# A change to a kernel

A Trainium2 kernel in raw Bass. Each change is traced through the code before it is run; then its result is given, and at the end why.

## The inputs

From the reference program:

~~~python
kernel_name = 'mk_gnn_ffn_d2_gnn_r64_843c2a'
~~~

The reference program's inputs, by name, type and shape:

~~~text
x: float32 [10000, 512]
src: int32 [5000]
dst: int32 [5000]
edge_attr_8: float32 [5000, 8]
L0_gnn_gamma: float32 [3, 512]
L0_gnn_beta: float32 [3, 512]
L0_gnn_W: float32 [3, 512, 512]
L0_gnn_b: float32 [3, 512]
L0_ffn_W_router: float32 [512, 32]
L0_ffn_b_router: float32 [32]
L0_ffn_W_up: float32 [8, 512, 1365]
L0_ffn_b_up: float32 [8, 1365]
L0_ffn_W_down: float32 [32, 1365, 512]
L0_ffn_b_down: float32 [32, 512]
L1_gnn_Wq: float32 [512, 512]
L1_gnn_bq: float32 [512]
L1_gnn_Wk: float32 [512, 512]
L1_gnn_bk: float32 [512]
L1_gnn_Wv: float32 [512, 512]
L1_gnn_bv: float32 [512]
L1_gnn_Wo: float32 [512, 512]
L1_gnn_bo: float32 [512]
L1_ffn_router_w: float32 [512, 8]
L1_ffn_w1: float32 [8, 512, 32]
L1_ffn_b1: float32 [8, 32]
L1_ffn_w2: float32 [8, 32, 512]
L1_ffn_b2: float32 [8, 512]
~~~

## The kernel

This version passes the check below. Parts that the changes do not touch are left out, as marked.

~~~python
from contextlib import ExitStack
import concourse.bass as bass
from concourse import mybir
F32 = mybir.dt.float32
BF16 = mybir.dt.bfloat16
I32 = mybir.dt.int32
U32 = mybir.dt.uint32
F32R = mybir.dt.float32r
ALU = mybir.AluOpType
ACT = mybir.ActivationFunctionType
AX = mybir.AxisListType
P = 128
# ... lines 13 to 24 left out
    def sb(self, name, shape, dt=F32):
        return self.stack.enter_context(self.nc.sbuf_tensor(f"{self.name}_{name}", shape, dt))
    def ps(self, name, shape, dt=F32):
        return self.stack.enter_context(self.nc.psum_tensor(f"{self.name}_{name}", shape, dt))
    def sem(self, name):
        self.used.append(self.nc.alloc_semaphore(f"{self.name}_{name}"))
        return self.used[-1]
    def sems(self, name, n):
        return [self.sem(f"{name}{i}") for i in range(n)]
    def block(self):
        return self.stack.enter_context(self.nc.Block())
class Chain:
    def __init__(self, eng, sem, per_tile=0):
        self.eng, self.sem, self.per_tile, self.base, self.n = eng, sem, per_tile, 0, 0
    def at(self, t):
        self.base, self.n = t * self.per_tile, 0
    def __call__(self, ins):
        self.go(ins)
        self.wait(self.n)
    def go(self, ins):
        self.n += 1
        ins.then_inc(self.sem, 1)
    def wait(self, n):
        self.eng.wait_ge(self.sem, self.base + n)
    def end(self):
        assert self.n == self.per_tile, (self.n, self.per_tile)
def tiles(eng, n, stages, ring=2):
    most = max(lag for lag, _ in stages)
    start = -(-(most + ring) // ring) * ring
    stop = start + max(0, (n - 1 - start) // ring) * ring
    def step(s, r):
        for lag, f in stages:
            if not isinstance(s, int) or 0 <= s - lag < n:
                f(s - lag, (r - lag) % ring)
    for s in range(start):
        step(s, s)
    if stop > start:
        with eng.Fori(start // ring, stop // ring) as i:
            for r in range(ring):
                step(i * ring + r, r)
    for s in range(max(start, stop), n + most):
        step(s, s)
def at_least(eng, sem, t, back, scale=1):
    if not isinstance(t, int) or t - back >= 0:
        eng.wait_ge(sem, (t - back + 1) * scale)
def landed(eng, sems, t, j, ring, back=0):
    if not isinstance(t, int) or t - back * ring >= 0:
        eng.wait_ge(sems[j], (t - j + (1 - back) * ring) * (16 // ring))
def landed_n(eng, sems, t, j, ring, n, back=0):
    if not isinstance(t, int) or t - back * ring >= 0:
        eng.wait_ge(sems[j], (t - j + (1 - back) * ring) * (16 * n // ring))
def pair_landed(eng, sems, t, j, n, back=0):
# ... lines 77 to 79 left out
def layer_norm(v, chain, x, st, mv, rows, waited):
    chain(v.bn_stats(st[0:rows, :], x))
    v.sem_inc(waited, 1)
    chain(v.bn_aggr(mv[0:rows, 0:2], st[0:rows, :]))
    chain(v.tensor_scalar(mv[0:rows, 2:3], mv[0:rows, 1:2], EPS, None, ALU.add))
# ... lines 85 to 87 left out
    g.ident = top.sb("ident", [P, P])
    g.ones = top.sb("ones", [P, P])
    g.onesb = top.sb("onesb", [P, P], BF16)
    g.before = top.sb("before", [P, P])
    g.upto = top.sb("upto", [P, P], BF16)
    g.after = top.sb("after", [P, P])
    g.count = top.sb("count", [P, P])
    g.pidx = top.sb("pidx", [P, 1])
    g.minus_half = top.sb("minus_half", [P, 64])
# ... lines 97 to 119 left out
def index_tables(nc, g, place, recD, recS, edge0, src, dst, attr):
    ET, EP, NH, PAD, ZERO, N = g.ET, g.EP, g.NH, g.PAD, g.ZERO, g.N
    E = src.shape[0]
    FULL = E // ET
# ... lines 124 to 141 left out
        pick = ph.sb("pick", [NH, 2, 2, P])
# ... lines 143 to 145 left out
        earlier = ph.sb("earlier", [P, ET, 2])
        place_f = ph.sb("place_f", [P, 2, ET])
        deg = ph.sb("deg", [P, 2, ET])
        norm = ph.sb("norm", [P, 2, ET])
        psH = ph.ps("psH", [P, 2, 512])
        psL = ph.ps("psL", [P, 4, 512])
        psN = ph.ps("psN", [P, 512])
        keyed, padded, loaded, hot, summed, counted, totals, firsts, based, turned = (
            ph.sem(n) for n in ("keyed", "padded", "loaded", "hot", "summed", "counted", "totals", "firsts", "based", "turned"))
        picked, looked, look_step, degrees, norms, setup = (
            ph.sem(n) for n in ("picked", "looked", "look_step", "degrees", "norms", "setup"))
# ... lines 157 to 249 left out
            def take(t, j):
                at_least(v, looked, t, 0)
                chain.at(t)
                at_least(v, look_step, t, 1, 5)
                chain.go(v.tensor_tensor(prod[:, 0:3, :], psL[:, j, 0:3 * P].rearrange("p (c l) -> p c l", l=P),
                                         is_lo[:, 0, t, :].unsqueeze(1).to_broadcast([P, 3, P]), ALU.mult))
                chain.go(v.tensor_tensor(prod[:, 3:5, :], psL[:, 2 + j, 0:2 * P].rearrange("p (c l) -> p c l", l=P),
                                         is_lo[:, 1, t, :].unsqueeze(1).to_broadcast([P, 2, P]), ALU.mult))
                for n in range(2):
                    chain.go(v.scalar_tensor_tensor(same[:, n, :],
                                                    row[:, n, :].rearrange("p (q t) -> p t q", t=ET)[:, t, :],
                                                    keyf[:, n, bass.ds(t, 1)], g.after[:, :], ALU.is_equal, ALU.mult,
                                                    accum_out=earlier[:, t, n:n + 1]))
                chain.wait(2)
                chain.go(v.tensor_reduce(look[:, t, :], prod[:, :, :], AX.X, ALU.add))
                chain.end()
# ... lines 266 to 287 left out
def gcn_tables(nc, g, top):
    ET, EP = g.ET, g.EP
# ... lines 290 to 300 left out
        parts = ph.sb("parts", [1, 2, EP], F32R)
        turned = ph.sb("turned", [ET, 2, P])
        psT = ph.ps("psT", [P, 512])
        loaded, transposed, copied, stored, rows, step_done, one, scanned, high, split, placed = (
            ph.sem(n) for n in ("loaded", "transposed", "copied", "stored", "rows", "step", "one", "scanned", "high",
                                "split", "placed"))
# ... lines 307 to 360 left out
    D, NT, ET, R = g.D, g.NT, g.ET, 8
    assert NT in (2 * ET - 1, 2 * ET)
    with Phase(nc, "stats") as ph:
        xt = ph.sb("xt", [P, R, D])
        xn = ph.sb("xn", [P, R, D])
        xsq = ph.sb("xsq", [P, R, D])
        st = ph.sb("st", [P, R, 6])
        mv = ph.sb("mv", [P, R, 3])
        rstd = ph.sb("rstd", [P, R])
# ... lines 370 to 374 left out
        loaded, stored = ph.sems("loaded", R), ph.sems("stored", R // 2)
        cleared, stat_step, rooted, normed, squared, summed, all_summed, headed, staged, waited = (
            ph.sem(n) for n in ("cleared", "stat_step", "rooted", "normed", "squared", "summed", "all_summed", "headed",
                                "staged", "waited"))
# ... lines 379 to 401 left out
            def norm(t, j):
                r = node_rows(g, t)
                at_least(v, rooted, t, 0)
                at_least(v, summed, t, R)
                v.tensor_scalar(xn[0:r, j, :], xt[0:r, j, :], mv[0:r, j, 0:1], rstd[0:r, j:j + 1],
                                ALU.subtract, ALU.mult).then_inc(normed, 1)
# ... lines 408 to 457 left out
    D, ET, N, R = g.D, g.ET, g.N, 4
    C = D // P
    with Phase(nc, f"gcn{layer}") as ph:
        wt = ph.sb("wt", [P, C, D])
# ... lines 462 to 468 left out
        bias = ph.sb("bias", [P, D])
# ... lines 470 to 476 left out
        idx = ph.sb("idx", [P, R, 1], I32)
        xt = ph.sb("xt", [P, R, D])
        xn = ph.sb("xn", [P, R, D]) if first else xt
        st = ph.sb("st", [P, R, 6])
        mv = ph.sb("mv", [P, R, 3])
        rstd = ph.sb("rstd", [P, R])
# ... lines 483 to 490 left out
        psS = ph.ps("psS", [P, 512])
# ... lines 492 to 494 left out
        landed_x, stored = ph.sems("gathered", R), ph.sems("stored", R)
        weights, summed, moments, rooted_c, scaled, projected_c, ready, prep, vrow = (
            ph.sem(n) for n in ("weights", "summed", "moments", "rooted_c", "scaled", "projected_c", "ready", "prep", "vrow"))
        staged, stat_step, rooted, normed, aggregated, carried, wstaged, projected, rectified, differed, squared, \
            added = (ph.sem(n) for n in ("staged", "stat_step", "rooted", "normed", "aggregated", "carried", "wstaged",
                                              "projected", "rectified", "differed", "squared", "added"))
        high, low, vparts, w_high = ph.sem("high"), ph.sem("low"), ph.sem("vparts"), ph.sem("w_high")
        zeroed, zero_stored, waited = ph.sem("zeroed"), ph.sem("zero_stored"), ph.sem("waited")
# ... lines 503 to 660 left out
            def norm(s, j):
                at_least(v, rooted, s, 0)
                at_least(v, aggregated, s, R)
                v.tensor_scalar(xn[:, j, :], xt[:, j, :], mv[:, j, 0:1], rstd[:, j:j + 1],
                                ALU.subtract, ALU.mult).then_inc(normed, 1)
# ... lines 666 to 686 left out
def route(nc, g, x, W_router, b_router, probs):
    D, NT, N, R = g.D, g.NT, g.N, 4
    C = D // P
    X = W_router.shape[1]
    TT = probs.shape[1]
# ... lines 692 to 694 left out
        idx = ph.sb("idx", [P, R, 1], I32)
        xt = ph.sb("xt", [P, R, D])
        gt = ph.sb("gt", [P, R, D])
        xn = ph.sb("xn", [P, R, D])
        xT = ph.sb("xT", [P, R, D])
        st = ph.sb("st", [P, R, 6])
        mv = ph.sb("mv", [P, R, 3])
        rstd = ph.sb("rstd", [P, R])
        most = ph.sb("most", [P, TT])
        whole = ph.sb("whole", [P, TT])
        psT = ph.ps("psT", [P, 2, 512])
        psR = ph.ps("psR", [P, 2, 512])
        loaded, gathered, stored, nstored = (ph.sems(n, R) for n in ("loaded", "gathered", "stored", "nstored"))
        weights, staged, mixed, stat_step, rooted, normed, turned, copied, routed, taken, waited = (
            ph.sem(n) for n in ("weights", "staged", "mixed", "stat_step", "rooted", "normed", "turned", "copied",
                                "routed", "taken", "waited"))
# ... lines 711 to 766 left out
            def copy(t, j):
                r = node_rows(g, t)
                at_least(act, normed, t, 0)
                act.dma_start(g.xn[bass.ds(t * P, r), :], xn[0:r, j, :]).then_inc(nstored[j], 16)
                at_least(act, turned, t, 0)
                at_least(act, routed, t, R)
                act.copy(xT[:, j, :], psT[:, j % 2, :]).then_inc(copied, 1)
# ... lines 774 to 781 left out
            def mix(t, j):
                landed(v, loaded, t, j, R)
                landed(v, gathered, t, j, R)
                at_least(v, rooted, t, R)
                v.tensor_tensor(xt[:, j, :], xt[:, j, :], gt[:, j, :], ALU.add).then_inc(mixed, 1)
                at_least(v, mixed, t, 0)
                chain.at(t)
                layer_norm(v, chain, xt[:, j, :], st[:, j, :], mv[:, j, :], P, waited)
                chain.end()
            def norm(t, j):
                at_least(v, rooted, t, 0)
                at_least(v, turned, t, R)
                landed(v, nstored, t, j, R, 1)
                v.tensor_scalar(xn[:, j, :], xt[:, j, :], mv[:, j, 0:1], rstd[:, j:j + 1],
                                ALU.subtract, ALU.mult).then_inc(normed, 1)
            def take(t, j):
                at_least(v, routed, t, 0)
                if isinstance(t, int) and t == 0:
                    v.wait_ge(weights, 32)
                v.tensor_tensor(probs[:, t, :], psR[:, j % 2, 0:X], br[:, :], ALU.add).then_inc(taken, 1)
# ... lines 802 to 813 left out
def choose(nc, g, probs, K, upto_tile, in_tile):
    TT, X = probs.shape[1], probs.shape[2]
    Q = P // X
    J = TT // Q
# ... lines 818 to 820 left out
    with Phase(nc, "choose") as ph:
        turned = ph.sb("turned", [P, J, P])
        count = ph.sb("count", [P, 1])
# ... lines 824 to 830 left out
        both = ph.sb("both", [P, 2])
# ... lines 832 to 835 left out
        rank = ph.sb("rank", [P, TT, X])
# ... lines 837 to 843 left out
        summed, summed_sb, prefixed, marked, marks_pe, marks_sb, stored, final = (
# ... lines 845 to 965 left out
def slot_rows(nc, g, K, upto_tile, in_tile, tile_of, rest, row):
    X, TT = upto_tile.shape[1], upto_tile.shape[2]
    Q = tile_of.shape[1]
    S = K // Q
    with Phase(nc, "slots") as ph:
# ... lines 971 to 975 left out
        begun, found_step = ph.sem("begun"), ph.sem("found_step")
        block = ph.block()
        @block.gpsimd
        def _(pool):
            begin = Chain(pool, begun)
# ... lines 981 to 995 left out
def experts(nc, g, K, tile_of, rest, row, W_up, b_up, W_down, b_down):
    D, R, Q, X = g.D, 4, tile_of.shape[1], tile_of.shape[2]
    C = D // P
    GR = X // W_up.shape[0]
    F = W_up.shape[2]
    S = K // Q
    M = -(-F // P)
    FULL = F // P
# ... lines 1004 to 1014 left out
    with Phase(nc, "experts") as ph:
# ... lines 1016 to 1034 left out
        hid = ph.sb("hid", [P, 4, K])
        hid_hi = ph.sb("hid_hi", [P, M, K], F32R)
        hid_lo = ph.sb("hid_lo", [P, M, K], F32R)
        psT = ph.ps("psT", [P, 2, 512])
        psU = ph.ps("psU", [P, U, 512])
        psO = ph.ps("psO", [P, Q, 512])
# ... lines 1041 to 1043 left out
        staged, located, turned, x_high, x_low, up_high, up_low, dn_high, dn_low, upped, activated = (
            ph.sem(n) for n in ("staged", "located", "turned", "x_high", "x_low", "up_high", "up_low", "dn_high",
                                "dn_low", "upped", "activated"))
        hid_low, downed, out_step, waited = (ph.sem(n) for n in ("hid_low", "downed", "out_step", "waited"))
        block = ph.block()
        @block.sync
        def _(sp):
# ... lines 1051 to 1056 left out
            def load(e, j):
# ... lines 1058 to 1064 left out
                for k in range(B):
# ... lines 1066 to 1068 left out
                    whole = [m for m in batch[k] if m < FULL]
# ... lines 1070 to 1109 left out
        def _(pe):
            def turn(e, j, q):
# ... lines 1112 to 1153 left out
        def _(act):
# ... lines 1155 to 1172 left out
            def activate(e, j):
                for m in range(M):
# ... lines 1175 to 1180 left out
                    act.activation(hid_hi[0:width[m], m, :], psU[0:width[m], m % U, 0:K], ACT.Silu,
                                   bias=bup[0:width[m], bass.ds(e // GR, 1), m])
                    act.activation(hid[0:width[m], n, :], psU[0:width[m], m % U, 0:K], ACT.Silu,
                                   bias=bup[0:width[m], bass.ds(e // GR, 1), m]).then_inc(activated, 1)
# ... lines 1185 to 1241 left out
def attention_scores(nc, g, H, Wqkv, bqkv, score, value):
    D, ET = g.D, g.ET
    C, R, DK = D // P, 2, g.D // H
    with Phase(nc, "score") as ph:
# ... lines 1246 to 1249 left out
        bias = ph.sb("bias", [P, 3, D])
        idx = ph.sb("idx", [P, R, 2], I32)
        xt = ph.sb("xt", [P, R, 2, D])
        xn = ph.sb("xn", [P, R, 2, D])
        x_hi = ph.sb("x_hi", [P, R, 2, D], F32R)
        x_lo = ph.sb("x_lo", [P, R, 2, D], F32R)
        st = ph.sb("st", [P, R, 2, 6])
        mv = ph.sb("mv", [P, R, 2, 2])
        ve = ph.sb("ve", [P, R, 2])
        rstd = ph.sb("rstd", [P, R, 2])
# ... lines 1260 to 1262 left out
        psT = ph.ps("psT", [P, 2, 512])
        psP = ph.ps("psP", [P, 6, 512])
        gathered = ph.sems("gathered", R)
        weights, staged, stat_step, rooted, normed, turned, high, low, projected, score_step, waited = (
            ph.sem(n) for n in ("weights", "staged", "stat_step", "rooted", "normed", "turned", "high", "low",
                                "projected", "score_step", "waited"))
# ... lines 1269 to 1282 left out
        def _(pool):
            pool.wait_ge(edges, 16)
            def gather(t, j):
# ... lines 1286 to 1294 left out
            def root(t, j):
# ... lines 1296 to 1300 left out
        def _(pe):
# ... lines 1302 to 1304 left out
            def turn(t, j):
# ... lines 1306 to 1326 left out
        def _(act):
# ... lines 1328 to 1332 left out
            def heighten(t, j):
                at_least(act, projected, t, 2, 3)
                at_least(act, turned, t, 0, 2)
                act.copy(x_hi[:, j, :, :], psT[:, :, :]).then_inc(high, 1)
            tiles(act, ET, [(0, heighten)], R)
        @block.vector
        def _(v):
            v.wait_ge(weights, 96)
            v.wait_ge(edges, 16)
            for n in range(3):
                v.wait_ge(w_high, n + 1)
                ins = v.tensor_tensor(w_lo[:, n, :, :], raw[:, n * C:(n + 1) * C, :], w_hi[:, n, :, :], ALU.subtract)
# ... lines 1345 to 1347 left out
            def stats(t, j):
# ... lines 1349 to 1353 left out
                for n in range(2):
                    v.sem_inc(waited, 1)
# ... lines 1356 to 1358 left out
            def norm(t, j):
                at_least(v, rooted, t, 0)
                at_least(v, turned, t, R, 2)
                for n in range(2):
                    ins = v.tensor_scalar(xn[:, j, n, :], xt[:, j, n, :], mv[:, j, n, 0:1], rstd[:, j, n:n + 1],
                                          ALU.subtract, ALU.mult)
                ins.then_inc(normed, 1)
            def lower(t, j):
                at_least(v, high, t, 0)
                v.tensor_tensor(x_lo[:, j, :, :], psT[:, :, :], x_hi[:, j, :, :], ALU.subtract).then_inc(low, 1)
            def take(t, j):
                scores.at(t)
                if isinstance(t, int) and t == 0:
                    v.wait_ge(w_low, 1)
                v.wait_ge(projected, 3 * t + 1)
                scores(v.tensor_tensor(q[:, :], psP[:, j * 3, :], bias[:, 0, :], ALU.add))
                v.wait_ge(projected, 3 * t + 2)
                scores(v.tensor_tensor(k[:, :], psP[:, j * 3 + 1, :], bias[:, 1, :], ALU.add))
                scores(v.tensor_tensor(q[:, :], q[:, :], k[:, :], ALU.mult))
                scores(v.tensor_reduce(dots[:, :], q[:, :].rearrange("p (h d) -> p h d", h=H), AX.X, ALU.add))
                scores(v.tensor_scalar(dots[:, :], dots[:, :], float(DK) ** -0.5, None, ALU.mult))
                scores(v.tensor_tensor(score[:, t, :], dots[:, :], g.edgeS[:, t, 4:12], ALU.add))
                v.wait_ge(projected, 3 * t + 3)
                scores(v.tensor_tensor(value[:, t, :], psP[:, j * 3 + 2, :], bias[:, 2, :], ALU.add))
                scores.end()
            tiles(v, ET, [(4, take), (2, lower), (1, norm), (0, stats)], R)
def attention_weights(nc, g, H, score):
    ET, EP = g.ET, g.EP
    G = 4
    BIG = 1e30
    with Phase(nc, "weigh") as ph:
# ... lines 1390 to 1395 left out
        psT = ph.ps("psT", [P, 2, 512])
        psB = ph.ps("psB", [P, 2, 512])
        inverse = ph.sb("inverse", [P, ET * H])
        turned, copied, shifted, raised, step_done, totalled, back, keys = (
            ph.sem(n) for n in ("turned", "copied", "shifted", "raised", "step", "totalled", "back", "keys"))
# ... lines 1401 to 1403 left out
        def _(sp):
            sp.dma_start(key[:, :], g.rowsS.partition_broadcast(H)).then_inc(keys, 16)
        @block.tensor
        def _(pe):
            for k in range(ET // G):
                if k >= 2:
                    pe.wait_ge(copied, k - 1)
                for m in range(G):
                    mm = pe.transpose(psT[0:H, k % 2, m * P:(m + 1) * P], score[:, k * G + m, :], g.ident[:, :])
                mm.then_inc(turned, 1)
# ... lines 1414 to 1419 left out
        def _(act):
            for k in range(ET // G):
                act.wait_ge(turned, k + 1)
                act.copy(a[:, k * 512:(k + 1) * 512], psT[0:H, k % 2, :]).then_inc(copied, 1)
# ... lines 1424 to 1426 left out
        def _(v):
# ... lines 1428 to 1431 left out
            step(v.tensor_tensor(goes_on[:, 1:EP], key[:, 1:EP], key[:, 0:EP - 1], ALU.is_equal))
            step(v.tensor_scalar(bar[:, 0:EP], goes_on[:, :], -1.0, BIG, ALU.add, ALU.mult))
            before, behind = bar[:, 0:EP], bar[:, 1:EP + 1]
            v.wait_ge(copied, ET // G)
            step(v.tensor_tensor_scan(b[:, :], before, a[:, :], -BIG, ALU.add, ALU.max))
            step(v.tensor_tensor_scan(c[:, ::-1], behind[:, ::-1], b[:, ::-1], -BIG, ALU.add, ALU.max))
            step(v.tensor_tensor(a[:, :], a[:, :], c[:, :], ALU.subtract))
            v.sem_inc(shifted, 1)
# ... lines 1440 to 1442 left out
            v.sem_inc(totalled, 1)
# ... lines 1444 to 1446 left out
def attention_rows(nc, g, H, Wo, bo, weight, value):
    D, ET, R = g.D, g.ET, 4
    C = D // P
    with Phase(nc, "mixv") as ph:
        wt = ph.sb("wt", [P, C, D])
# ... lines 1452 to 1456 left out
        bias = ph.sb("bias", [P, D])
# ... lines 1458 to 1465 left out
        stored = ph.sems("stored", R)
        weights, zeroed, zero_stored, weighted, aggregated, carried, projected, biased = (
            ph.sem(n) for n in ("weights", "zeroed", "zero_stored", "weighted", "aggregated", "carried", "projected",
                                "biased"))
        keys, linked, high, low, w_high, w_low = (
            ph.sem(n) for n in ("keys", "linked", "high", "low", "w_high", "w_low"))
# ... lines 1472 to 1475 left out
        def _(sp):
            sp.dma_start(wt[:, :, :], Wo.rearrange("(c p) n -> p c n", p=P)).then_inc(weights, 16)
            sp.dma_start(bias[:, :], bo.partition_broadcast(P)).then_inc(weights, 16)
            sp.dma_start(key[:, 0:ET, :].rearrange("p t l -> p (t l)"), g.rowsS.partition_broadcast(P)).then_inc(keys, 16)
            sp.wait_ge(weights, 32)
            sp.dma_start(g.attn[g.ZERO:g.ZERO + 1, :], bias[0:1, :]).then_inc(zero_stored, 16)
            def store(s, j):
                at_least(sp, biased, s, 0)
                sp.dma_start(g.attn[bass.ds(tile(s) * P, P), :], row[:, j, :]).then_inc(stored[j], 16)
            tiles(sp, ET, [(0, store)], R)
            for j in range(R):
                sp.wait_ge(stored[j], 16 * (ET // R))
# ... lines 1488 to 1492 left out
        def _(pe):
# ... lines 1494 to 1500 left out
            def project(s, j):
                if isinstance(s, int) and s == 0:
# ... lines 1503 to 1512 left out
        def _(act):
            act.wait_ge(weights, 32)
            act.copy(w_hi[:, :, :], wt[:, :, :]).then_inc(w_high, 1)
            def heighten(s, j):
                at_least(act, carried, s, 0, C)
                at_least(act, projected, s, R)
                act.copy(agg_hi[:, j, :, :], agg[:, j, :, :]).then_inc(high, 1)
            tiles(act, ET, [(0, heighten)], R)
        @block.vector
        def _(v):
# ... lines 1523 to 1525 left out
            v.wait_ge(weights, 32)
            v.wait_ge(w_high, 1)
            v.tensor_tensor(w_lo[:, :, :], wt[:, :, :], w_hi[:, :, :], ALU.subtract).then_inc(w_low, 1)
            v.wait_ge(keys, 16)
            def weigh(s, j):
                at_least(v, aggregated, s, R)
                v.tensor_scalar(same[:, j, :], key[:, tile(s), :], g.edgeS[:, tile(s), 0:1], None, ALU.is_equal)
                v.tensor_tensor(wv[:, j, :].rearrange("p (h d) -> p h d", h=H),
                                value[:, tile(s), :].rearrange("p (h d) -> p h d", h=H),
                                weight[:, tile(s), :].unsqueeze(2).to_broadcast([P, H, D // H]), ALU.mult)\
                    .then_inc(weighted, 1)
            def compare(s, j):
                at_least(v, carried, s, R, C)
                v.tensor_scalar(link[:, j, :], key[:, tile(s), :], key[:, tile(s) + 1, 0:1], None, ALU.is_equal)\
                    .then_inc(linked, 1)
            def carry(s, j):
                at_least(v, aggregated, s, 0)
                at_least(v, carried, s, 1, C)
                at_least(v, linked, s, 0)
                at_least(v, low, s, R)
                for h in range(C):
                    of = zero[:, 0:1] if isinstance(s, int) and s == 0 else agg[:, (j - 1) % R, h, 0:1]
                    v.scalar_tensor_tensor(agg[:, j, h, :], link[:, j, :], of, psA[:, j, h * P:(h + 1) * P],
                                           ALU.mult, ALU.add).then_inc(carried, 1)
            def lower(s, j):
                at_least(v, high, s, 0)
                v.tensor_tensor(agg_lo[:, j, :, :], agg[:, j, :, :], agg_hi[:, j, :, :], ALU.subtract).then_inc(low, 1)
            def add_bias(s, j):
                at_least(v, projected, s, 0)
                landed(v, stored, s, j, R, 1)
# ... lines 1556 to 1567 stand in the diff
        w2t = ph.sb("w2t", [P, HC, D])
# ... lines 1569 to 1623 stand in the diff
                sp.dma_start(xt[0:r, j, :], g.x[bass.ds(t * P, r), :]).then_inc(loaded[j], 16)
# ... lines 1625 to 1656 stand in the diff
            def turn(t, j):
# ... lines 1658 to 1779 stand in the diff
    E = src.shape[0]
    g.EP = -(-E // P) * P
    g.ET = g.EP // P
    g.NT = -(-g.N // P)
    g.NH = g.NT + 1
    g.PAD = g.NH * P - 1
    g.ZERO = g.EP
    def scratch(name, shape):
        return nc.dram_tensor(name, shape, F32, kind="Internal").ap()
    g.recD = scratch("recD", [g.EP + 1, 4])
    g.recS = scratch("recS", [g.EP + 1, 12])
    g.rowsD = scratch("rowsD", [2, g.EP])
    g.rowsS = scratch("rowsS", [g.EP])
    g.attn = scratch("attn", [g.EP + 1, g.D])
    g.conv = [scratch(f"conv{n}", [g.EP + 1, g.D]) for n in range(3)]
    g.x = scratch("x1", [g.N, g.D])
    g.xn = scratch("xn", [g.N, g.D])
    g.marks = scratch("marks", [-(-g.NT // 16) * 16 * 32, 2, P])
    with Phase(nc, "all") as top:
        constants(nc, g, top)
        g.node_row = top.sb("node_row", [P, 2, g.NH], I32)
        with Phase(nc, "gnn0") as mid:
            total = mid.sb("total", [P, g.D])
            square = mid.sb("square", [P, g.D])
            with Phase(nc, "records") as sub:
                place = sub.sb("place", [P, 2, g.ET], I32)
# ... lines 1806 to 1815 left out
        X = w["L0_ffn_W_router"].shape[1]
        Q = P // X
        TT = -(-g.NT // (4 * Q)) * 4 * Q
        K = g.N // X
        with Phase(nc, "ffn0") as mid:
            parts = -(-K // P)
            tile_of, rest, row = (mid.sb(n, [P, parts, X]) for n in ("tile_of", "rest", "row"))
# ... lines 1823 to 1838 left out
        cap = -(-g.N * 5 // 16)
        cap = max(1, min(-(-cap // 128) * 128, g.N))
        top_two(nc, g, out, w["L1_ffn_router_w"], w["L1_ffn_w1"], w["L1_ffn_b1"], w["L1_ffn_w2"], w["L1_ffn_b2"], cap)
# ... lines 1842 to 1859 left out
~~~

## The check

Each version is built for the chip and then run in the instruction-level simulator with its race detector on. The run must end, and the outputs must be finite and agree with the reference within bounds. A version can fail by a data race, a semaphore race, a deadlock, NaN or inf, wrong values, a read of memory that it has not written, or a refusal by the build. The simulator fills memory that was never written with NaN and refuses most reads of bytes that still belong to an earlier tile.

## Change 1, to the kernel above

~~~diff
--- before.py
+++ after.py
@@ -1556,12 +1556,13 @@
                 v.tensor_tensor(row[:, j, :], psZ[:, j % 2, :], bias[:, :], ALU.add).then_inc(biased, 1)
             tiles(v, ET, [(5, lower), (6, add_bias), (3, carry), (1, compare), (0, weigh)], R)
 def top_two(nc, g, out, router_w, w1, b1, w2, b2, cap):
-    D, NT, N, R = g.D, g.NT, g.N, 8
+    D, NT, N, R, S = g.D, g.NT, g.N, 16, 4
     C = D // P
     X, F = w1.shape[0], w1.shape[2]
     HID = X * F
     A = HID + X
     HC = HID // P
+    K3 = 3 * X
     assert HC * P == HID and X == 8
     with Phase(nc, "two") as ph:
         wt = ph.sb("wt", [P, C, A])
@@ -1569,55 +1570,62 @@
         w2_hi = ph.sb("w2_hi", [P, HC, D], F32R)
         w2_lo = ph.sb("w2_lo", [P, HC, D], F32R)
         b2t = ph.sb("b2t", [X, D])
-        b1t = ph.sb("b1t", [P, HID])
-        idx = ph.sb("idx", [P, R, 1], I32)
+        b2_hi = ph.sb("b2_hi", [X, D], F32R)
+        b2_lo = ph.sb("b2_lo", [X, D], F32R)
+        b2x = ph.sb("b2x", [K3, D], F32R)
+        b1row = ph.sb("b1row", [1, HID])
+        b1rest = ph.sb("b1rest", [1, HID])
+        b1parts = ph.sb("b1parts", [1, 3, A], BF16)
+        b1x = ph.sb("b1x", [3, A], BF16)
+        afterb = ph.sb("afterb", [P, P], BF16)
+        idx = ph.sb("idx", [P, S, 1], I32)
         xt = ph.sb("xt", [P, R, D])
-        gt = ph.sb("gt", [P, R, D])
-        xn = ph.sb("xn", [P, R, D])
-        xT = ph.sb("xT", [P, R, D])
-        st = ph.sb("st", [P, R, 6])
-        mv = ph.sb("mv", [P, R, 3])
-        rstd = ph.sb("rstd", [P, R])
-        pre = ph.sb("pre", [P, R, HID])
-        hid = ph.sb("hid", [P, R, HID])
-        scaled = ph.sb("scaled", [P, R, A])
-        h_hi = ph.sb("h_hi", [P, R, HC, P], F32R)
-        h_lo = ph.sb("h_lo", [P, R, HC, P], F32R)
-        weightT = ph.sb("weightT", [X, R, P])
-        top8 = ph.sb("top8", [P, R, 8])
-        at8 = ph.sb("at8", [P, R, 8], U32)
-        gap = ph.sb("gap", [P, R, 1])
-        th = ph.sb("th", [P, R, 1])
-        picked = ph.sb("picked", [P, R, 2, X])
-        more = ph.sb("more", [P, R, X])
-        chosen = ph.sb("chosen", [P, R, X], BF16)
-        before = ph.sb("before", [P, R, X], BF16)
-        share = ph.sb("share", [P, R, X])
-        res = ph.sb("res", [P, R, D])
+        xn = ph.sb("xn", [P, S, D])
+        xT = ph.sb("xT", [P, S, D])
+        st = ph.sb("st", [P, S, 6])
+        mv = ph.sb("mv", [P, S, 3])
+        rstd = ph.sb("rstd", [P, S])
+        shift = ph.sb("shift", [P, S])
+        hid = ph.sb("hid", [P, S, HID])
+        scaled = ph.sb("scaled", [P, S, HID + K3])
+        h_hi = ph.sb("h_hi", [P, S, HC, P], F32R)
+        h_lo = ph.sb("h_lo", [P, S, HC, P], F32R)
+        weightT = ph.sb("weightT", [K3, S, P], F32R)
+        top8 = ph.sb("top8", [P, S, 8])
+        at8 = ph.sb("at8", [P, S, 8], U32)
+        gap = ph.sb("gap", [P, S, 1])
+        th = ph.sb("th", [P, S, 1])
+        picked = ph.sb("picked", [P, S, 2, X])
+        more = ph.sb("more", [P, S, X])
+        chosen = ph.sb("chosen", [P, S, X], BF16)
+        share = ph.sb("share", [P, S, X])
+        weight = ph.sb("weight", [P, S, X])
+        res = ph.sb("res", [P, S, D])
         psT = ph.ps("psT", [P, 2, 512])
         psH = ph.ps("psH", [P, 2, 512])
         psR = ph.ps("psR", [P, 512])
         psS = ph.ps("psS", [P, 512])
         psO = ph.ps("psO", [P, 2, 512])
-        loaded, gathered, stored = (ph.sems(n, R) for n in ("loaded", "gathered", "stored"))
-        weights, staged, mixed, stat_step, rooted, normed, turned, copied, hidden, pick_step, bent, curved, ranked = (
-            ph.sem(n) for n in ("weights", "staged", "mixed", "stat_step", "rooted", "normed", "turned", "copied",
+        loaded, gathered = (ph.sems(n, R) for n in ("loaded", "gathered"))
+        stored = ph.sems("stored", S)
+        weights, staged, stat_step, rooted, normed, turned, copied, hidden, pick_step, bent, curved, ranked = (
+            ph.sem(n) for n in ("weights", "staged", "stat_step", "rooted", "normed", "turned", "copied",
                                 "hidden", "pick_step", "bent", "curved", "ranked"))
-        scale_step, scaled_turned, scaled_low, scaled_copied, combined, taken, finished, waited, begun, halved = (
-            ph.sem(n) for n in ("scale_step", "scaled_turned", "scaled_low", "scaled_copied", "combined", "taken", "finished",
-                                "waited", "begun", "halved"))
+        scale_step, scaled_turned, scaled_low, scaled_copied, combined, finished, waited, begun, parts, placed, halved, weight_low, prepared = (
+            ph.sem(n) for n in ("scale_step", "scaled_turned", "scaled_low", "scaled_copied", "combined", "finished",
+                                "waited", "begun", "parts", "placed", "halved", "weight_low", "prepared"))
         block = ph.block()
-        PICK, SCALE = 8, 3
+        PICK, SCALE = 6, 5
         @block.sync
         def _(sp):
+            sp.dma_start(b1row[:, :], b1.rearrange("e f -> (e f)").rearrange("(o n) -> o n", o=1)).then_inc(weights, 16)
+            sp.dma_start(b2t[:, :], b2).then_inc(weights, 16)
+            sp.dma_start(w2t[:, :, :], w2.rearrange("e f h -> (e f) h").rearrange("(k p) h -> p k h", p=P))\
+                .then_inc(weights, 16)
             for c in range(C):
                 sp.dma_start(wt[:, c, 0:HID].rearrange("p (e f) -> p e f", f=F),
                              w1[:, c * P:(c + 1) * P, :].rearrange("e p f -> p e f")).then_inc(weights, 16)
             sp.dma_start(wt[:, :, HID:A], router_w.rearrange("(c p) e -> p c e", p=P)).then_inc(weights, 16)
-            sp.dma_start(w2t[:, :, :], w2.rearrange("e f h -> (e f) h").rearrange("(k p) h -> p k h", p=P))\
-                .then_inc(weights, 16)
-            sp.dma_start(b2t[:, :], b2).then_inc(weights, 16)
-            sp.dma_start(b1t[:, :], b1.rearrange("e f -> (e f)").partition_broadcast(P)).then_inc(weights, 16)
             def load(t, j):
                 r = node_rows(g, t)
                 at_least(sp, finished, t, R)
@@ -1625,32 +1633,31 @@
             def store(t, j):
                 r = node_rows(g, t)
                 at_least(sp, finished, t, 0)
-                sp.dma_start(out[bass.ds(t * P, r), :], res[0:r, j, :]).then_inc(stored[j], 16)
-            tiles(sp, NT, [(8, store), (0, load)], R)
-            for j in range(R):
-                sp.wait_ge(stored[j], 16 * len(range(j, NT, R)))
+                sp.dma_start(out[bass.ds(t * P, r), :], res[0:r, j % S, :]).then_inc(stored[j % S], 16)
+            tiles(sp, NT, [(16, store), (0, load)], R)
+            for j in range(S):
+                sp.wait_ge(stored[j], 16 * len(range(j, NT, S)))
         @block.gpsimd
         def _(pool):
             def gather(t, j):
-                at_least(pool, mixed, t, R)
-                landed(pool, gathered, t, j, R, 1)
-                pool.tensor_copy(idx[:, j, :], g.node_row[:, 0, bass.ds(t, 1)]).then_inc(staged, 1)
+                landed(pool, loaded, t, j, R)
+                at_least(pool, staged, t, S)
+                pool.tensor_copy(idx[:, j % S, :], g.node_row[:, 0, bass.ds(t, 1)]).then_inc(staged, 1)
                 at_least(pool, staged, t, 0)
                 pool.sem_inc(waited, 1)
-                pool.indirect_dma_start(gt[:, j, :], None, g.attn,
-                                        bass.IndirectOffsetOnAxis(ap=idx[:, j, :], axis=0)).then_inc(gathered[j], 16)
-            def mix(t, j):
-                landed(pool, loaded, t, j, R)
-                landed(pool, gathered, t, j, R)
-                pool.tensor_tensor(xt[:, j, :], xt[:, j, :], gt[:, j, :], ALU.add).then_inc(mixed, 1)
+                pool.indirect_dma_start(xt[:, j, :], None, g.attn,
+                                        bass.IndirectOffsetOnAxis(ap=idx[:, j % S, :], axis=0),
+                                        compute_op=ALU.add).then_inc(gathered[j], 16)
             def root(t, j):
                 at_least(pool, stat_step, t, 0, 3)
-                at_least(pool, normed, t, R)
-                pool.tensor_tensor(rstd[:, j:j + 1], mv[:, j, 2:3], g.minus_half[:, 0:1], ALU.pow).then_inc(rooted, 1)
-            def finish(t, j):
-                at_least(pool, taken, t, 0)
-                pool.tensor_tensor(res[:, j, :], res[:, j, :], xt[:, j, :], ALU.add).then_inc(finished, 1)
-            tiles(pool, NT, [(8, finish), (2, root), (0, gather), (1, mix)], R)
+                at_least(pool, normed, t, S)
+                pool.tensor_tensor(rstd[:, j % S:j % S + 1], mv[:, j % S, 2:3], g.minus_half[:, 0:1], ALU.pow)\
+                    .then_inc(rooted, 1)
+                pool.wait_ge(rooted, t * 2 + 1)
+                pool.sem_inc(waited, 1)
+                pool.tensor_scalar(shift[:, j % S:j % S + 1], mv[:, j % S, 0:1], -1.0, rstd[:, j % S:j % S + 1],
+                                   ALU.mult, ALU.mult).then_inc(rooted, 1)
+            tiles(pool, NT, [(4, root), (0, gather)], R)
         @block.tensor
         def _(pe):
             pe.wait_ge(weights, 16 * (C + 4))
@@ -1658,122 +1665,153 @@
                 at_least(pe, normed, t, 0)
                 at_least(pe, copied, t, 2)
                 for c in range(C):
-                    mm = pe.transpose(psT[:, j % 2, c * P:(c + 1) * P], xn[:, j, c * P:(c + 1) * P], g.ident[:, :])
+                    mm = pe.transpose(psT[:, j % 2, c * P:(c + 1) * P], xn[:, j % S, c * P:(c + 1) * P], g.ident[:, :])
                 mm.then_inc(turned, 1)
             def hide(t, j):
                 at_least(pe, copied, t, 0)
                 at_least(pe, pick_step, t, 2, PICK)
+                at_least(pe, curved, t, 2)
+                if isinstance(t, int) and t == 0:
+                    pe.wait_ge(placed, 64)
                 for c in range(C):
-                    mm = pe.matmul(psH[:, j % 2, 0:A], xT[:, j, c * P:(c + 1) * P], wt[:, c, :],
-                                   start=(c == 0), stop=(c == C - 1))
-                mm.then_inc(hidden, 1)
+                    pe.matmul(psH[:, j % 2, 0:A], xT[:, j % S, c * P:(c + 1) * P], wt[:, c, :],
+                              start=(c == 0), stop=False)
+                pe.matmul(psH[:, j % 2, 0:A], g.onesb[0:3, :], b1x[:, :], start=False, stop=True).then_inc(hidden, 1)
             def rank(t, j):
                 at_least(pe, pick_step, t, 0, PICK)
                 at_least(pe, scale_step, t, 1, SCALE)
-                pe.matmul(psR[:, 0:X], g.upto[:, :], chosen[:, j, :], start=True, stop=False)
-                pe.matmul(psR[:, 0:X], g.onesb[:, :], before[:, j, :], start=False, stop=True).then_inc(ranked, 1)
+                first = isinstance(t, int) and t == 0
+                if first:
+                    pe.wait_ge(begun, 1)
+                else:
+                    pe.matmul(psR[:, 0:X], afterb[:, :], chosen[:, (j - 1) % S, :], start=False, stop=False,
+                              skip_group_check=True)
+                pe.matmul(psR[:, 0:X], g.upto[:, :], chosen[:, j % S, :], start=first, stop=True,
+                          skip_group_check=True).then_inc(ranked, 1)
             def turn_scaled(t, j):
                 at_least(pe, scale_step, t, 0, SCALE)
+                at_least(pe, weight_low, t, 0)
                 at_least(pe, scaled_copied, t, 1)
                 at_least(pe, scaled_low, t, 1)
                 for c in range(HC):
-                    pe.transpose(psS[:, c * P:(c + 1) * P], scaled[:, j, c * P:(c + 1) * P], g.ident[:, :])
-                pe.transpose(psS[0:X, HC * P:(HC + 1) * P], scaled[:, j, HID:A], g.ident[:, :]).then_inc(scaled_turned, 1)
+                    pe.transpose(psS[:, c * P:(c + 1) * P], scaled[:, j % S, c * P:(c + 1) * P], g.ident[:, :])
+                pe.transpose(psS[0:K3, HC * P:(HC + 1) * P], scaled[:, j % S, HID:HID + K3], g.ident[:, :])\
+                    .then_inc(scaled_turned, 1)
             def combine(t, j):
                 at_least(pe, scaled_copied, t, 0)
-                at_least(pe, taken, t, 2)
+                at_least(pe, finished, t, 2)
+                at_least(pe, scaled_low, t, 0)
                 if isinstance(t, int) and t == 0:
-                    pe.wait_ge(halved, 2)
-                at_least(pe, scaled_low, t, 0)
+                    pe.wait_ge(halved, 1)
                 for c in range(HC):
-                    pe.matmul(psO[:, j % 2, :], h_hi[:, j, c, :], w2_hi[:, c, :], start=(c == 0), stop=False)
-                    pe.matmul(psO[:, j % 2, :], h_hi[:, j, c, :], w2_lo[:, c, :], start=False, stop=False)
-                    pe.matmul(psO[:, j % 2, :], h_lo[:, j, c, :], w2_hi[:, c, :], start=False, stop=False)
-                pe.matmul(psO[:, j % 2, :], weightT[:, j, :], b2t[:, :], start=False, stop=True).then_inc(combined, 1)
-            tiles(pe, NT, [(4, combine), (3, turn_scaled), (2, rank), (1, hide), (0, turn)], R)
+                    pe.matmul(psO[:, j % 2, :], h_hi[:, j % S, c, :], w2_hi[:, c, :], start=(c == 0), stop=False)
+                    pe.matmul(psO[:, j % 2, :], h_hi[:, j % S, c, :], w2_lo[:, c, :], start=False, stop=False)
+                    pe.matmul(psO[:, j % 2, :], h_lo[:, j % S, c, :], w2_hi[:, c, :], start=False, stop=False)
+                pe.matmul(psO[:, j % 2, :], weightT[:, j % S, :], b2x[:, :], start=False, stop=True).then_inc(combined, 1)
+            tiles(pe, NT, [(10, combine), (6, rank), (4, hide), (2, turn), (8, turn_scaled)], R)
         @block.scalar
         def _(act):
+            act.wait_ge(parts, 2)
+            act.dma_start(b1x[:, :], b1parts[:, :, :]).then_inc(placed, 16)
+            for k, part in enumerate((b2_hi, b2_hi, b2_lo)):
+                act.dma_start(b2x[k * X:(k + 1) * X, :].bitcast(F32), part[:, :].bitcast(F32)).then_inc(placed, 16)
+            def norm(t, j):
+                at_least(act, rooted, t, 0, 2)
+                at_least(act, turned, t, S)
+                act.activation(xn[:, j % S, :], xt[:, j, :], ACT.Identity, bias=shift[:, j % S:j % S + 1],
+                               scale=rstd[:, j % S:j % S + 1]).then_inc(normed, 1)
             def copy(t, j):
                 at_least(act, turned, t, 0)
-                at_least(act, hidden, t, R)
-                act.copy(xT[:, j, :], psT[:, j % 2, :]).then_inc(copied, 1)
+                at_least(act, hidden, t, S)
+                act.copy(xT[:, j % S, :], psT[:, j % 2, :]).then_inc(copied, 1)
+            def curve(t, j):
+                at_least(act, hidden, t, 0)
+                at_least(act, scale_step, t, S, SCALE)
+                act.activation(hid[:, j % S, :], psH[:, j % 2, 0:HID], ACT.Gelu_apprx_tanh).then_inc(curved, 1)
             def bend(t, j):
-                act.wait_ge(pick_step, t * PICK + 3)
-                act.activation(th[:, j, :], gap[:, j, :], ACT.Tanh, scale=0.5).then_inc(bent, 1)
-                at_least(act, scale_step, t, R, SCALE)
-                act.activation(hid[:, j, :], pre[:, j, :], ACT.Gelu_apprx_tanh).then_inc(curved, 1)
+                at_least(act, pick_step, t, 0, PICK)
+                at_least(act, scale_step, t, S, SCALE)
+                act.activation(th[:, j % S, :], gap[:, j % S, :], ACT.Tanh, scale=0.5).then_inc(bent, 1)
             def copy_scaled(t, j):
                 at_least(act, scaled_turned, t, 0)
-                at_least(act, combined, t, R)
-                act.copy(h_hi[:, j, :, :].rearrange("p c l -> p (c l)"), psS[:, 0:HC * P])
-                act.copy(weightT[:, j, :], psS[0:X, HC * P:(HC + 1) * P]).then_inc(scaled_copied, 1)
-            def take(t, j):
-                at_least(act, combined, t, 0)
-                landed(act, stored, t, j, R, 1)
-                act.copy(res[:, j, :], psO[:, j % 2, :]).then_inc(taken, 1)
-            tiles(act, NT, [(5, take), (3, copy_scaled), (1, bend), (0, copy)], R)
+                at_least(act, combined, t, S)
+                act.copy(h_hi[:, j % S, :, :].rearrange("p c l -> p (c l)"), psS[:, 0:HC * P])
+                act.copy(weightT[:, j % S, :], psS[0:K3, HC * P:(HC + 1) * P]).then_inc(scaled_copied, 1)
+            tiles(act, NT, [(9, copy_scaled), (6, bend), (5, curve), (3, copy), (1, norm)], R)
         @block.vector
         def _(v):
-            begin = Chain(v, begun)
-            begin(v.memset(before[:, 0, :], 0.0))
+            v.tensor_copy(afterb[:, :], g.after[:, :]).then_inc(begun, 1)
+            prep = Chain(v, prepared)
+            prep(v.memset(b1parts[:, :, :], 0.0))
             v.wait_ge(weights, 16 * (C + 4))
-            begin(v.tensor_scalar(w2_hi[:, :, :], w2t[:, :, :], 0.5, None, ALU.mult))
+            prep(v.tensor_copy(b1parts[:, 0, 0:HID], b1row[:, :]))
+            prep(v.tensor_tensor(b1rest[:, :], b1row[:, :], b1parts[:, 0, 0:HID], ALU.subtract))
+            prep(v.tensor_copy(b1parts[:, 1, 0:HID], b1rest[:, :]))
+            prep(v.tensor_tensor(b1parts[:, 2, 0:HID], b1rest[:, :], b1parts[:, 1, 0:HID], ALU.subtract))
+            v.sem_inc(parts, 1)
+            prep(v.tensor_scalar(b2_hi[:, :], b2t[:, :], 0.5, None, ALU.mult))
+            prep(v.scalar_tensor_tensor(b2_lo[:, :], b2t[:, :], 0.5, b2_hi[:, :], ALU.mult, ALU.subtract))
+            v.sem_inc(parts, 1)
+            prep(v.tensor_scalar(w2_hi[:, :, :], w2t[:, :, :], 0.5, None, ALU.mult))
             v.scalar_tensor_tensor(w2_lo[:, :, :], w2t[:, :, :], 0.5, w2_hi[:, :, :], ALU.mult, ALU.subtract)\
                 .then_inc(halved, 1)
-            v.tensor_scalar(b2t[:, :], b2t[:, :], 0.5, None, ALU.mult).then_inc(halved, 1)
             chain = Chain(v, stat_step, 3)
             picks = Chain(v, pick_step, PICK)
             scales = Chain(v, scale_step, SCALE)
             def stats(t, j):
-                at_least(v, rooted, t, R)
-                at_least(v, mixed, t, 0)
+                landed(v, gathered, t, j, R)
+                at_least(v, rooted, t, S, 2)
                 chain.at(t)
-                layer_norm(v, chain, xt[:, j, :], st[:, j, :], mv[:, j, :], P, waited)
+                layer_norm(v, chain, xt[:, j, :], st[:, j % S, :], mv[:, j % S, :], P, waited)
                 chain.end()
-            def norm(t, j):
-                at_least(v, rooted, t, 0)
-                at_least(v, turned, t, R)
-                v.tensor_scalar(xn[:, j, :], xt[:, j, :], mv[:, j, 0:1], rstd[:, j:j + 1],
-                                ALU.subtract, ALU.mult).then_inc(normed, 1)
             def pick(t, j):
                 at_least(v, hidden, t, 0)
-                at_least(v, curved, t, R)
-                at_least(v, ranked, t, 3)
+                at_least(v, bent, t, S)
+                at_least(v, ranked, t, S - 1)
                 v.sem_inc(waited, 1)
                 picks.at(t)
+                k = j % S
                 logit = psH[:, j % 2, HID:A]
-                picks.go(v.max(top8[:, j, :], logit))
-                picks.go(v.tensor_tensor(pre[:, j, :], psH[:, j % 2, 0:HID], b1t[:, :], ALU.add))
-                picks.wait(1)
-                picks.go(v.tensor_tensor(gap[:, j, :], top8[:, j, 0:1], top8[:, j, 1:2], ALU.subtract))
-                picks(v.max_index(at8[:, j, :], top8[:, j, :], logit))
-                picks(v.tensor_tensor(picked[:, j, :, :], g.count[:, 0:X].unsqueeze(1).to_broadcast([P, 2, X]),
-                                      at8[:, j, 0:2].unsqueeze(2).to_broadcast([P, 2, X]), ALU.is_equal))
-                picks.go(v.tensor_tensor(chosen[:, j, :], picked[:, j, 0, :], picked[:, j, 1, :], ALU.add))
-                picks.go(v.tensor_tensor(more[:, j, :], picked[:, j, 0, :], picked[:, j, 1, :], ALU.subtract))
-                picks.wait(6)
-                picks(v.tensor_tensor(before[:, (j + 1) % R, :], before[:, j, :], chosen[:, j, :], ALU.add))
+                picks(v.max(top8[:, k, :], logit))
+                picks.go(v.tensor_tensor(gap[:, k, :], top8[:, k, 0:1], top8[:, k, 1:2], ALU.subtract))
+                picks(v.max_index(at8[:, k, :], top8[:, k, :], logit))
+                picks(v.tensor_tensor(picked[:, k, :, :], g.count[:, 0:X].unsqueeze(1).to_broadcast([P, 2, X]),
+                                      at8[:, k, 0:2].unsqueeze(2).to_broadcast([P, 2, X]), ALU.is_equal))
+                picks.go(v.tensor_tensor(chosen[:, k, :], picked[:, k, 0, :], picked[:, k, 1, :], ALU.add))
+                picks.go(v.tensor_tensor(more[:, k, :], picked[:, k, 0, :], picked[:, k, 1, :], ALU.subtract))
                 picks.end()
             def scale(t, j):
                 at_least(v, bent, t, 0)
-                at_least(v, scaled_turned, t, R)
+                at_least(v, pick_step, t, 0, PICK)
+                at_least(v, scaled_turned, t, S)
                 scales.at(t)
-                scales(v.scalar_tensor_tensor(share[:, j, :], more[:, j, :], th[:, j, :], chosen[:, j, :],
+                k = j % S
+                scales(v.scalar_tensor_tensor(share[:, k, :], more[:, k, :], th[:, k, :], chosen[:, k, :],
                                               ALU.mult, ALU.add))
                 at_least(v, ranked, t, 0)
                 at_least(v, curved, t, 0)
-                scales(v.scalar_tensor_tensor(scaled[:, j, HID:A], psR[:, 0:X], float(cap), share[:, j, :],
+                scales(v.scalar_tensor_tensor(weight[:, k, :], psR[:, 0:X], float(cap), share[:, k, :],
                                               ALU.is_le, ALU.mult))
-                scales(v.tensor_tensor(scaled[:, j, 0:HID].rearrange("p (e f) -> p e f", f=F),
-                                       hid[:, j, :].rearrange("p (e f) -> p e f", f=F),
-                                       scaled[:, j, HID:A].unsqueeze(2).to_broadcast([P, X, F]), ALU.mult))
+                whole = scaled[:, k, HID:HID + X]
+                scales.go(v.tensor_copy(scaled[:, k, HID:HID + X].bitcast(F32R), weight[:, k, :]))
+                scales.go(v.tensor_copy(scaled[:, k, HID + 2 * X:HID + K3].bitcast(F32R), weight[:, k, :]))
+                scales.go(v.tensor_tensor(scaled[:, k, 0:HID].rearrange("p (e f) -> p e f", f=F),
+                                          hid[:, k, :].rearrange("p (e f) -> p e f", f=F),
+                                          weight[:, k, :].unsqueeze(2).to_broadcast([P, X, F]), ALU.mult))
                 scales.end()
+                v.wait_ge(scale_step, t * SCALE + 3)
+                v.tensor_tensor(scaled[:, k, HID + X:HID + 2 * X], weight[:, k, :], whole, ALU.subtract)\
+                    .then_inc(weight_low, 1)
             def lower(t, j):
                 at_least(v, scaled_copied, t, 0)
-                at_least(v, combined, t, R)
-                v.tensor_tensor(h_lo[:, j, :, :].rearrange("p c l -> p (c l)"), psS[:, 0:HC * P],
-                                h_hi[:, j, :, :].rearrange("p c l -> p (c l)"), ALU.subtract).then_inc(scaled_low, 1)
-            tiles(v, NT, [(5, lower), (4, scale), (3, pick), (1, norm), (0, stats)], R)
+                at_least(v, combined, t, S)
+                v.tensor_tensor(h_lo[:, j % S, :, :].rearrange("p c l -> p (c l)"), psS[:, 0:HC * P],
+                                h_hi[:, j % S, :, :].rearrange("p c l -> p (c l)"), ALU.subtract).then_inc(scaled_low, 1)
+            def finish(t, j):
+                at_least(v, combined, t, 0)
+                landed(v, stored, t, j % S, S, 1)
+                v.tensor_tensor(res[:, j % S, :], psO[:, j % 2, :], xt[:, j, :], ALU.add).then_inc(finished, 1)
+            tiles(v, NT, [(11, finish), (7, scale), (9, lower), (5, pick), (0, stats)], R)
 def program(nc, x, src, dst, edge_attr_8, out, **w):
     g = Shared()
     g.N, g.D = x.shape
~~~

### Trace

1. Hunks in order.
   - Header: R becomes 16, S=4 is new, K3=3·X=24.
   - Buffers: `b1t`, `gt`, `pre`, `before` go. `b2_hi/b2_lo/b2x`, `b1row/b1rest/b1parts/b1x`, `afterb`, `shift`, `weight` arrive. Most rings shrink from 8 to S=4, and `xt` grows to 16.
   - Semaphores: `mixed` and `taken` go. `parts`, `placed`, `weight_low`, `prepared` arrive.
   - sync: weights load first, and store lag becomes 16.
   - gpsimd: the gather accumulates into `xt`; `root` gains `shift`.
   - tensor: bias by matmul, `rank` becomes a running PSUM sum, `combine` uses `b2x`, and stage lags change.
   - scalar: `norm` moves here, the `b1x`/`b2x` DMAs are added, `take` goes.
   - vector: preparation, `pick` of 6, `scale` of 5 plus `weight_low`, `finish`.

2. Sizes. HC·P==HID and psS holds `(HC+1)*P` columns in 512, so HC≤3. psH holds A=HID+8≤512. `copy` moves a 512-wide psT into `xT` of width D, so D=512 and C=4. HID is 256 or 384. Growth: `xt` gains 8·2 KiB=16 KiB. `gt` frees 16 KiB; halving `xn`, `xT` and `res` frees 24 KiB; `pre` and the others free more. PSUM: psT 2, psH 2, psR 1, psS 1, psO 2 = 8 banks, unchanged. Space closes.

3. Loop helper with ring 16: most=16 in sync, so start=32; R=16 divides 16 in `landed`: `(t-j+ring)*(16//16)`. For t=j that is 16; for t=j+16 it is 32. Correct. In `finish`, `landed(v, stored, t, j % S, S, 1)`: for t=5, j%S=1: (5-1+0)*4=16, the store of tile 1. Correct. Inside the Fori, j=(r-lag)%16, and t≡j mod 16 because start is a multiple of 16, so j%4=t%4 and j%2=t%2. For pool, most=4: start=ceil(20/16)·16=32. For pe, most=10, start 32; act 9, 32; v 11, 32. Closes.

4. Weights: the sync DMAs are b1row, b2t, w2t, C of wt and the router, C+4 in all, and both waits are `16 * (C + 4)`. Closes.

5. Does the sync order deadlock? `load` waits `finished` t-16+1. The stage list is `(16, store), (0, load)`: at step s, store(s-16) waits finished of s-16, and load(s) needs the same. Loads 0..15 come first, then finish(0) is awaited at step 16. finish(0) needs load(0) only. Is the `xt` slot free on load? finish(t-16) reads `xt` last on vector. Other readers: act `norm`, which is upstream of `finish`; the chain through normed, turned and combined orders it. Stats precede. Closes.

6. Gather: `pool.indirect_dma_start(xt..., compute_op=ALU.add)` from Pool: the Trainium skill's DMA page makes accumulate SWDGE only, which this is. The first writer is awaited by `landed(pool, loaded, t, j, R)`. The destination rows are distinct partitions, so no element is named twice. For the last tile, `load` fills r rows only: if r<P, are the remaining rows of `xt` slot j unwritten? The gather adds to all 128 partitions. If NT>16, the slot holds an earlier tile's finite rows; those rows are stale but written. The old code's `xt` add over all P carried the same need over a ring of 8. If NT<=16, rows r..127 would be unwritten in the new code. What is NT? The old version needs NT>8, or N a multiple of 128. `g.marks` and TT hint at nothing numeric; `cap = max(1, min(..., g.N))` is no number either. When rows are stale with NT>16, the stale rows contain x+attn of tile t-16, finite, and the pad index of `node_row` names a valid row, as before.

7. Bounds on NT: `assert NT in (2 * ET - 1, 2 * ET)` stands in the stats phase. Vector `tiles` lag there and R=8 do not fix NT. `attention_rows` computes `16 * (ET // R)` with R=4, so ET is a multiple of 4. `G = 4` likewise. NT is then 7, 8, 15, 16, 23, 24, 31, 32 and so on. The old top-two loop uses `len(range(j, NT, R))`, allowing anything. attention's `a[:, k*512...]` has ET·P columns: `key`, `a`, `b`, `c` in f32 are four of ET·512 bytes, and `goes_on`, `bar` in BF16 are half that each. ET=16 gives about 40 KiB; ET=32 about 80 KiB. `index_tables` uses `earlier`, `place_f`. In that phase `row[:, n, :]` is [P,2,EP]. All fit. So NT=16 with a partial tail cannot be excluded by these bounds, but a kernel with a ring of 16 and a start of 32 steps is drawn for more tiles: with NT<=48 the Fori never runs. This point stays open at low weight.

8. `idx` reuse: `at_least(pool, staged, t, S)` only says staged of t-4, which is trivially true. The tensor_copy to `idx[:, j % S, :]` for t=4 must follow the gather DMA of t=0 having read its indices. What orders it? The old code had `landed(pool, gathered, t, j, R, 1)` for exactly this. The old wait on `gathered` is gone, yet the stages run `(4, root), (0, gather)`. At step 4, `root(0)` runs first and waits `stat_step`, which vector raises only after `landed(v, gathered, t, j, R)` for tile 0. So the write of `idx` slot 0 for t=4 follows the landing of gather 0. Closes.

9. `root` and `norm`. `rooted` now counts two per tile: pool waits `t * 2 + 1`, act waits `2(t+1)`, `stats` waits `rooted` of t-4 by 2 before rewriting `mv`. `rstd` and `shift` are freed by `normed` t-4. Identity gives x·rstd − mean·rstd. `xn` is freed by `turned` t-4. Closes.

10. Preparation. `b1parts` is zeroed whole, so its router columns are 0; the three parts are made under chained waits, then `parts` reaches 2. `placed` collects four DMAs, 64, awaited in full. `b2x` is [hi, hi, lo], 8 partitions each; both DMA sides are viewed as F32, so no cast. The source `b1parts[:, :, :]` is [1,3,A] against [3,A]: equal element counts, source steps inside one partition. Closes, subject to the builder accepting the differing dimensions.

11. `scale`. Calls: share 1, weight 2, hi copy 3, second hi copy 4, product 5; SCALE=5. The low part waits `t*SCALE+3`. Columns are [hi, lo, hi], against [hi, hi, lo]: products hi·hi, lo·hi, hi·lo. PE waits `scale_step` and `weight_low` before the transposes. `pick`: max 1, gap 2, index 3, picked 4, chosen 5, more 6; PICK=6. Closes.

12. `rank` as a running sum. Only t=0 has start; t≥1 adds `afterb` by chosen(t-1), then `upto` by chosen(t). In sum an earlier tile contributes after+upto, all ones, and the current tile its inclusive prefix, provided the two tables are complementary as their names and uses say (their construction is left out). Nothing else writes the psR bank, so its bits stay set. The read in `scale` is ordered by `ranked`, and the next write by `scale_step` t-1. `chosen` slot t%4 is read by ranks t-4 and t-3, and `pick` waits `ranked` t-3. Closes.

13. Deadlock over lags, taken at vector step t.
   - `finish(t-11)` needs `combine` at PE step t-1, which needs `lower(t-11)` at vector step t-2.
   - `scale(t-7)` needs `rank` at PE step t-1 and `bend` at act step t-1.
   - `lower(t-9)` needs `copy_scaled(t-9)` at act step t, which needs `turn_scaled` at PE step t-1 and everything in act step t-1, including `norm(t-2)`, whose `root` needs `stats(t-2)` at vector step t-2.
   - `pick(t-5)` needs `hide` at PE step t-1, which follows `turn(t-4)` and `copy(t-5)`.
   - Pool reaching `gather(t+1)` needs a load that waits `finished` t-15, at vector step t-4.
   
   Every edge ends in an earlier vector step. No cycle.

14. PSUM sharing. psO is read by vector only; `combine` waits `finished` t-2. psS is read by act, then by vector after `scaled_copied`, and the next transpose waits both. psH bank t%2 is read by act in `curve` and by vector in `pick`; both wait only `hidden` of t. Are these two reads ordered? No line does so. The Trainium skill's PSUM page says two engines on one bank × quadrant collide, reads included. On the chip this is a hazard. Two reads change no bytes, so an ordering check on accesses sees a conflict only if it models bank collisions for reads as well. The code cannot settle that. The writer side is covered: `hide` waits both `pick_step` and `curved` of t-2.

15. Slot reuse elsewhere: `th` and `hid` wait `scale_step` t-4; `gap` waits `bent` t-4; `h_hi`/`weightT` and `h_lo` wait `combined` t-4; `res` waits `stored` t-4; `scaled` waits `scaled_turned` t-4. Closes.

16. Weighing. Counts, slots, arithmetic and stage order hold. Two points remain open: the unordered pair of psH reads by act and vector (a bank conflict if reads count), and unwritten tail rows if NT were 16 or less with a partial last tile. The riskiest new access otherwise is the accumulating gather into `xt`, closed by `landed(pool, loaded, t, j, R)` before it and `landed(v, gathered, t, j, R)` after it. The forecast is a pass, with the psH reads as the main doubt.

Verdict before the run: it passes the check (chance of passing: 62 in 100).

### Result

The version failed with a data race.

~~~text
PsumBankConflict: PSUM bank conflict (core 0): DVE READ(two_psH) and the earlier Activation READ(two_psH) both use PSUM bank 2, partitions 0-31, and nothing orders them: the earlier instruction is Activation instruction #1899 and engine DVE is only synchronized with Activation instructions through #1895.
Prior Instruction I-23433 : ACT Activation wait:S[two_hidden]>=1 out=[dt.float32@two_hid_set:[[1024, 128], [1, 256]]] in=[dt.float32@two_psH_set:[[1024, 128], [1, 256]], 0, 1, 0] func=ActivationFunctionType.Gelu_apprx_tanh  update:S[two_curved]++1
Current Instruction I-24635 : DVE Max out=[dt.float32@two_top8_set:[[32, 128], [1, 8]]] in=[dt.float32@two_psH_set+256:[[1024, 128], [1, 8]]]  update:S[two_pick_step]++1
~~~

## Trying a fix

Step 14 found it: Activation #1899, the Gelu read of `two_psH` in `curve(0)`, and the DVE Max in `pick(0)` share bank 2, while DVE knows Activation only through #1895. `pick` must wait for `curved` of its own tile; `curve` precedes it naturally.

~~~diff
--- before.py
+++ after.py
@@ -1767,4 +1767,5 @@
             def pick(t, j):
                 at_least(v, hidden, t, 0)
+                at_least(v, curved, t, 0)
                 at_least(v, bent, t, S)
                 at_least(v, ranked, t, S - 1)
~~~

The added wait puts both `psH` reads of `pick` behind the Gelu read of the same tile, and `hide` of t+2 already waits for both engines. At vector step t it needs `curve(t-5)` at act step t, whose needs end in vector step t-1 or earlier, so no cycle appears. `psS` reads are already ordered by `scaled_copied`. Doubt remains over a hidden second fault, such as unwritten tail rows or the `b1x` and `b2x` copies. Chance of passing: 85 in 100.

The patched version passed the check.

The run confirms that the added wait removes the unordered pair and exposes no second fault in the simulator; the patched version was not run on a chip. The patch cures the fault and gives up DVE reading `logit` beside the Gelu. "`pick` must wait" is too strong: by the code `curve` could instead wait for the third `pick_step` count of its tile. "`curve` precedes it naturally" is no ordering; without the wait nothing enforces it.

## Why change 1 failed

The deciding rule is on the Trainium skill's PSUM page: two engines may not touch one bank and quadrant at once, reads included, whatever the columns.

Before the change only DVE read `psH`: it added `b1t` to the hidden part and wrote the sum to `pre`, and Activation read that SBUF buffer.

A chip would be harmed when the reads overlap: the page gives `PSUM_COLLISION` and wrong read data for ScalarE-read with VectorE-read (this kernel not run there).

The trace in hindsight. Step 14 reached the exact pair and wrote "Are these two reads ordered? No line does so." It then let the point go with "Two reads change no bytes" and "The code cannot settle that." That was assumed, not checked. The PSUM page it had just cited counts reads against reads, and the check fails a version for a data race, which is how the result classes this bank conflict. With both waits on `hidden` alone, the step should have ended as the finding. Step 16 repeated the discount by forecasting a pass.

Step 2 left HID as 256 or 384, though its limits also allow 128; the message's `two_psH_set+256` gives 256.

The second doubt, in steps 6 and 7, was unwritten tail rows of `xt` if NT were at most 16 with a partial last tile. The patched version touches nothing there and passed, so the doubt did not show at the tested shape; other shapes were not run.

Step 5's "finish(0) needs load(0) only" is false: the vector stream runs `stats` of tiles 0 to 10 before `finish(0)`, so loads 0 to 10 are needed; loads 0..15 come first, so its conclusion holds. Of the steps that carry the rest of the change, 8, 11 and 12 hold on recount.

To carry over. When a change lets a second engine read or write a PSUM bank, look for an order, by a direct wait or through another engine, between the two engines' accesses to that bank and quadrant; a shared wait on the matmul does not order two reads against each other, and disjoint columns do not help.
